# A change to a kernel

A Trainium2 kernel in Tile for eight cores. Each change is traced through the code before it is run; then its result is given, and at the end why.

## The inputs

From the reference program:

~~~python
kernel_name = 'mk_sandwich_d1_jaxref_r8_0d89ff'
~~~

The reference program's inputs, by name, type and shape, before any split over the cores:

~~~text
L0_attn_x: bfloat16 [16, 256, 128]
L0_attn_w_qkv: bfloat16 [128, 384]
L0_attn_w_out: bfloat16 [128, 128]
L0_attn_b_out: bfloat16 [128]
L0_ffn_ln1_w: bfloat16 [2, 128]
L0_ffn_ln1_b: bfloat16 [2, 128]
L0_ffn_ln2_w: bfloat16 [2, 128]
L0_ffn_ln2_b: bfloat16 [2, 128]
L0_ffn_wq: bfloat16 [2, 128, 128]
L0_ffn_wk: bfloat16 [2, 128, 128]
L0_ffn_wv: bfloat16 [2, 128, 128]
L0_ffn_wo: bfloat16 [2, 128, 128]
L0_ffn_bq: bfloat16 [2, 128]
L0_ffn_bk: bfloat16 [2, 128]
L0_ffn_bv: bfloat16 [2, 128]
L0_ffn_bo: bfloat16 [2, 128]
L0_ffn_gate_w: bfloat16 [2, 128, 8]
L0_ffn_gate_b: bfloat16 [2, 8]
L0_ffn_e_w1: bfloat16 [2, 8, 128, 512]
L0_ffn_e_b1: bfloat16 [2, 8, 512]
L0_ffn_e_w2: bfloat16 [2, 8, 512, 128]
L0_ffn_e_b2: bfloat16 [2, 8, 128]
~~~

## The kernel

This version passes the check below. Parts that the changes do not touch are left out, as marked.

~~~python
import concourse.bass as bass
from concourse import mybir
ACT = mybir.ActivationFunctionType
ALU = mybir.AluOpType
AX = mybir.AxisListType
F32 = mybir.dt.float32
BF = mybir.dt.bfloat16
U32 = mybir.dt.uint32
ENG = mybir.EngineType
T = 256
D = 128
NE = 8
SCALE = 8.0 ** -0.5
SHIFT = 16.0
NEG = -1e30
R_LO = 1e-36
R_HI = 1e30
BIG = 1e15
RUN = {0: 128, 1: 224, 2: 288}
NCOL = {"A": 320, "T": 320, "X": 512}
LAT = {"PE": 0.2, "V": 0.14, "A": 0.2, "P": 0.08, "Q": 0.0}
TABLE = 1.28
HANDICAP = {
    "chosen": 0.12,
    "gelu": 1.69,
    "late": 0.23,
    ("exp_stream", 0, 1): 1.48,
    ("exp_stream", 0, 2): 1.41,
    ("exp_stream", 1, 1): 0.35,
    ("gate", 0, 0): 0.04,
    ("gate", 0, 1): 0.03,
    ("gate", 1, 1): 0.04,
    ("score_stream", 1, 0): 0.09,
    ("seq", 0, 0): 0.54,
    ("seq", 0, 1): 0.34,
    ("value_stream", 1, 0): 0.16,
}
class Event:
    def __init__(self, time=None):
        self.time = time
class Slots:
    def __init__(self, n):
        self.freed = [0.0] * n
    @property
    def time(self):
        return self.freed[0] if self.freed else None
    def take(self):
        self.freed.pop(0)
    def free(self, t):
        self.freed.append(t)
        self.freed.sort()
class Order:
    def __init__(self):
        self.streams = []
        self.busy = {}
        self.table = "exp"
    def add(self, stream, key, t=0.0):
        self.streams.append([HANDICAP.get(key, 0.0), t, stream, next(stream)])
    def run(self):
        while self.streams:
            best = None
            for s in self.streams:
                eng, dur, at, evs = s[3]
                eng, _, table = eng.partition(":")
                times = [e.time for e in evs]
                if None in times:
                    continue
                start = self.busy.get(eng, 0.0)
                if table and table != self.table:
                    start += TABLE
                start = max([start, s[1] if at is None else at] + times)
                if best is None or start + s[0] < best[0]:
                    best = start + s[0], start, s, eng, table
            assert best is not None, "streams wait for each other"
            _, start, s, eng, table = best
            dur = s[3][1]
            self.table = table or self.table
            self.busy[eng] = start + dur
            s[1] = start + dur + LAT[eng]
            try:
                s[3] = s[2].send(s[1])
            except StopIteration:
                self.streams.remove(s)
def input_shard_spec():
    cores = ("core_a", "core_b", "hbm")
    return {
        "L0_attn_x": (cores, None, None),
        "L0_ffn_e_w1": (None, cores, None, None),
        "L0_ffn_e_b1": (None, cores, None),
    }
def kernel(tc, ins, outs):
    nc = tc.nc
    out = outs[0]
    g = lambda n: ins["L0_ffn_" + n]
    with tc.sbuf_pool(name="const", bufs=1) as cp, \
         tc.sbuf_pool(name="work", bufs=2) as wp, \
         tc.sbuf_pool(name="res", bufs=1) as rp, \
         tc.psum_pool(name="psA", bufs=2) as psA, \
         tc.psum_pool(name="psP", bufs=1) as psP, \
         tc.psum_pool(name="psM", bufs=3) as psM:
        ident = cp.tile([128, 128], BF, name="ident")
        nc.vector.memset(ident[:], 0.0)
        nc.gpsimd.affine_select(out=ident[:], in_=ident[:], pattern=[[-1, 128]], base=0,
                                channel_multiplier=1, compare_op=ALU.not_equal, fill=1.0)
        def load(name, shape, src, dt=BF):
            t = cp.tile(shape, dt, name=name)
            nc.sync.dma_start(out=t[:], in_=src)
            return t
        tokens = lambda s: ins["L0_attn_x"][s].rearrange("(b p) d -> p b d", b=2)
        xb = [load("xb0", [128, 2, D], tokens(0))]
        wqkv = load("wqkv", [128, 384], ins["L0_attn_w_qkv"][:, :])
        xb.append(load("xb1", [128, 2, D], tokens(1)))
        rows2 = cp.tile([4, D], BF, name="rows2")
        for i, n in enumerate(("ln2_w", "ln2_b")):
            nc.sync.dma_start(out=rows2[2 * i:2 * i + 2, :], in_=g(n)[:, :])
        w1own = load("w1own", [128, 2, 512], g("e_w1")[:, 0, :, :].rearrange("l d f -> d l f"))
        b1own = load("b1own", [1, 2, 512], g("e_b1")[:, 0, :].unsqueeze(0))
        rows1 = cp.tile([6, D], BF, name="rows1")
        for i, n in enumerate(("ln1_w", "ln1_b", "bv")):
            nc.sync.dma_start(out=rows1[2 * i:2 * i + 2, :], in_=g(n)[:, :])
        wl = cp.tile([128, 2, 4, D], BF, name="wl")
        for i, n in enumerate(("wq", "wk", "wv", "wo")):
            nc.sync.dma_start(out=wl[:, :, i, :], in_=g(n)[:, :, :].rearrange("l d e -> d l e"))
        w_out = load("w_out", [128, D], ins["L0_attn_w_out"][:, :])
        brow = cp.tile([128, 5, D], BF, name="brow")
        nc.vector.memset(brow[:], 0.0)
        nc.sync.dma_start(out=brow[0:1, 0, :], in_=ins["L0_attn_b_out"][:].unsqueeze(0))
        bqrow = load("bqrow", [1, 2, D], g("bq")[:, :].unsqueeze(0))
        borow = load("borow", [1, 2, D], g("bo")[:, :].unsqueeze(0))
        gw = load("gw", [128, 2, NE], g("gate_w")[:, :, :].rearrange("l d e -> d l e"))
        gbrow = load("gbrow", [1, 2, NE], g("gate_b")[:, :].unsqueeze(0))
        b2e = load("b2e", [NE, D], g("e_b2")[0, :, :])
        w2 = []
        for l in range(2):
            w2.append(cp.tile([128, NE, 4, D], BF, name=f"w2_{l}"))
            for e0 in range(0, NE, 2):
                nc.sync.dma_start(out=w2[l][:, e0:e0 + 2], in_=g("e_w2")[l, e0:e0 + 2].rearrange("e (p c) d -> p e c d", c=4))
        S_ = slice
        flat = lambda t: t.rearrange("p a b -> p (a b)")
        pmt = lambda shape, dt, name: psM.tile(shape, dt, name=name, tag="m")
        kept = {}
        def keep(name, shape, dt):
            if name not in kept:
                kept[name] = rp.tile(shape, dt, name=name)
            return kept[name]
        cols2 = cp.tile([128, 4], F32, name="cols2")
        cols2b = cp.tile([128, 4], BF, name="cols2b")
        cols1 = cp.tile([128, 6], F32, name="cols1")
        cols1b = cp.tile([128, 6], BF, name="cols1b")
        wf = cp.tile([128, 2, 3, D], BF, name="wf")
        bvc = cp.tile([128, 2], BF, name="bvc")
        w1f = cp.tile([128, NE, 2, 512], BF, name="w1f")
        gwf = cp.tile([128, NE], BF, name="gwf")
        gws = cp.tile([128, NE], F32, name="gws")
        mine = cp.tile([128, 2, 512], BF, name="mine")
        mhalf = cp.tile([128, 2], F32, name="mhalf")
        rcall = cp.tile([128, 6, 32], F32, name="rcall")
        jmask = cp.tile([128, 4, 4, 32], BF, name="jmask")
        ri = cp.tile([128, 4, 32], BF, name="ri")
        cm = cp.tile([128, 4, 32], BF, name="cm")
        cm1 = cp.tile([128, 32], BF, name="cm1")
        e0 = cp.tile([128, 128], BF, name="e0")
        identr = cp.tile([128, 128], BF, name="identr")
        e127 = cp.tile([1, 128], BF, name="e127")
        vblk_t = [cp.tile([128, 32, 36], BF, name=f"vblk{s}") for s in range(2)]
        vblk = [t[:].rearrange("p (i g) c -> p i g c", i=8) for t in vblk_t]
        hTm = [cp.tile([128, T], BF, name=f"hTm{s}") for s in range(2)]
        hsum = [cp.tile([128, 2], F32, name=f"hsum{s}") for s in range(2)]
        econ = cp.tile([128, 2], F32, name="econ")
        oner = cp.tile([1, 128], F32, name="oner")
        ones = cp.tile([128, 128], BF, name="ones")
        flag = cp.tile([128, 16], F32, name="flag")
        flags = cp.tile([128, 8, 16], F32, name="flags")
        causal = cp.tile([128, 4, 4, 32], BF, name="causal")
        sel = cp.tile([16, 4, 4, 32], BF, name="sel")
        iot = cp.tile([128, 2, NE], F32, name="iot")
        b2r = cp.tile([128, NE, D], BF, name="b2r")
        def network(exact):
            order = Order()
            m_slot, s_slot, po_slot, gt_slot = Slots(3), Slots(2), Slots(1), Slots(8)
            ev = {}
            for key in (("exps", 0), ("exps", 1), ("acc", -1)):
                ev[key] = Event(0.0)
            if exact:
                for key in ("wf", "brow", "gwf", "gws"):
                    ev[key,] = Event(0.0)
            def event(*key):
                return ev.setdefault(key, Event())
            def normalize(src, tag, dt=BF, mul=1.0, add=1e-5):
                st = wp.tile([128, 6], F32, name="st", tag="st" + tag)
                mv = wp.tile([128, 2], F32, name="mv", tag="mv" + tag)
                ve = wp.tile([128, 1], F32, name="ve", tag="ve" + tag)
                rs = wp.tile([128, 1], F32, name="rs", tag="rs" + tag)
                cen = wp.tile([128, D], dt, name="cen", tag="cen" + tag)
                yield "V", 0.2, None, ()
                nc.vector.bn_stats(st[:], src)
                t0 = yield "V", 0.08, None, ()
                nc.vector.bn_aggr(mv[:], st[:])
                yield "V", 0.07, None, ()
                nc.vector.tensor_scalar(ve[:], mv[:, 1:2], mul, add, op0=ALU.mult, op1=ALU.add)
                t = yield "P", 0.51, None, ()
                nc.gpsimd.tensor_tensor(rs[:], ve[:], mhalf[:, 0:1], op=ALU.pow)
                yield "V", 0.18, t0, ()
                nc.vector.tensor_scalar(cen[:], src, mv[:, 0:1], None, op0=ALU.subtract)
                return cen, rs, mv, t
            def scaled(cen, rs, tag, at):
                xh = wp.tile([128, D], BF, name="nrm", tag="nrm" + tag)
                yield "V", 0.17, at, ()
                nc.vector.tensor_scalar(xh[:], cen[:], rs[:], None, op0=ALU.mult)
                return xh
            def transposed(xh, tag, out=None, accum=None, finite=False):
                yield "PE", 0.22, None, (m_slot,)
                m_slot.take()
                p = pmt([128, 128], BF, "pT")
                nc.tensor.transpose(p[:], xh, ident[:])
                h = wp.tile([128, 128], BF, name="hT", tag="hT" + tag)[:] if out is None else out
                m_slot.free((yield "V", 0.14, None, ()))
                if finite:
                    nc.vector.tensor_scalar(h, p[:], BIG, -BIG, op0=ALU.min, op1=ALU.max)
                elif accum is None:
                    nc.vector.tensor_copy(h, p[0:h.shape[0], :])
                else:
                    nc.vector.tensor_scalar(h, p[0:h.shape[0], :], 1.0, None, op0=ALU.mult, op1=ALU.add, accum_out=accum)
                return h
            qk = {}
            RS = [S_(32 * q, 32 * q + 32) for q in range(4)]
            def keys_queries(s, h, a, hT, wq, wk, wv, bq, evs):
                tg = f"{s}{h}"
                yield "PE", 0.33 if bq is None else 0.43, None, (m_slot,) + evs
                m_slot.take()
                pqk = pmt([128, 2, 128], F32, "pqk")
                nc.tensor.matmul(pqk[:, 1, :], wk, hT, start=True, stop=True)
                nc.tensor.matmul(pqk[:, 0, :], wq, hT, start=True, stop=bq is None)
                if bq is not None:
                    nc.tensor.matmul(pqk[:, 0, :], bq, e0[:], start=False, stop=True)
                qkT = wp.tile([128, 2, 128], BF, name="qkT", tag="qkT" + tg)
                kb = wp.tile([128, 4, 4, 32], BF, name="kb", tag="kb" + tg)
                m_slot.free((yield "V", 0.33, None, ()))
                nc.vector.tensor_copy(qkT[:], pqk[:])
                event("kq", s, h, a).time = t = yield "V", 0.34, None, ()
                kTb = qkT[:, 1, :].rearrange("d (i r) -> d i r", r=32).unsqueeze(2).broadcast_to([128, 4, 4, 32])
                nc.vector.tensor_tensor(kb[:], kTb, jmask[:], op=ALU.mult)
                qk[s, h] = qkT[:, 0, :], kb
                if exact:
                    event("kq", s, h, a).time = None
                    yield from row_max(s, h, a)
                    event("kq", s, h, a).time = t
                yield "PE", 0.2, t - 0.4, (m_slot,)
                m_slot.take()
                pv = pmt([128, 4, 32], F32, "pv")
                wvj = wv.rearrange("d (g j f) -> d j g f", j=4, f=8)
                for i in range(4):
                    for j in range(4):
                        nc.tensor.matmul(pv[32 * j:32 * j + 32, i, :], hT[:, 32 * i:32 * i + 32], wvj[:, j],
                                         start=True, stop=True, skip_group_check=True)
                vc = wp.tile([128, 4, 4, 8], BF, name="vc", tag="vc" + tg)
                m_slot.free((yield "V", 0.2, None, ()))
                nc.vector.tensor_copy(vc[:].rearrange("p i g f -> p (i g f)"), flat(pv[:]))
                t = yield "P", 0.92, None, ((event("pv", s, 1, a - 1),) if a else ())
                for j in range(4):
                    r = S_(32 * j, 32 * j + 32)
                    nc.gpsimd.tensor_copy(vblk[s][r, 4 * h:4 * h + 4, :, 8 * j:8 * j + 8], vc[r])
                event("v", s, h, a).time = t
            mT = {}
            def row_max(s, h, a):
                mx = wp.tile([128, 2, 16], F32, name="rmx", tag="rmx")
                for hk in range(h + 1):
                    for q in range(4):
                        yield "PE", 1.0, None, (m_slot,) + (() if hk == h else (event("kq", s, 0, a),))
                        m_slot.take()
                        ps = pmt([128, 512], F32, "psm")
                        nc.tensor.matmul(ps[:], qk[s, h][0][RS[q], :], qk[s, hk][1][RS[q]].rearrange("p i j r -> p (i j r)"),
                                         start=True, stop=hk != h)
                        if hk == h:
                            nc.tensor.matmul(ps[:], ident[:], causal[:].rearrange("p i j r -> p (i j r)"), start=False, stop=True)
                        m_slot.free((yield "V", 0.6, None, ()))
                        nc.vector.tensor_reduce(mx[:, hk, 4 * q:4 * q + 4], ps[:].rearrange("p (i j r) -> p j i r", i=4, j=4),
                                                axis=AX.XY, op=ALU.max)
                yield "V", 0.5, None, ()
                if h:
                    nc.vector.tensor_tensor(mx[:, 0], mx[:, 0], mx[:, 1], op=ALU.max)
                mb = wp.tile([128, 2, 16], BF, name="rmb", tag="rmb")
                nc.vector.tensor_copy(mb[:, 0], mx[:, 0])
                nc.vector.tensor_tensor(mb[:, 1], mx[:, 0], mb[:, 0], op=ALU.subtract)
                yield "PE", 0.3, None, (m_slot,)
                m_slot.take()
                p = pmt([16, 2, 128], BF, "pmT")
                for k in range(2):
                    nc.tensor.transpose(p[:, k, :], mb[:, k, :], ident[:])
                mT[s, h] = wp.tile([16, 2, 128], BF, name="rmT", tag=f"rmT{s}{h}")
                m_slot.free((yield "V", 0.3, None, ()))
                nc.vector.tensor_copy(mT[s, h][:], p[:])
            def less_max(d, q, s, h, c0):
                for k in range(2 if exact else 0):
                    nc.tensor.matmul(d, sel[:, q].rearrange("h j r -> h (j r)"), mT[s, h][:, k, c0:128], start=False, stop=k == 1,
                                     skip_group_check=True)
            tiles, pes = {}, {}
            UNITS = [("A", 0), ("A", 1), ("T", 0), ("X", 0), ("T", 1), ("X", 1)]
            def score_stream(s, a):
                for kind, p in UNITS:
                    hk, hq = {"A": (0, 0), "T": (1, 1), "X": (0, 1)}[kind]
                    t = yield "PE", 0.5, None, (s_slot, event("kq", s, hk, a), event("kq", s, hq, a))
                    s_slot.take()
                    kb, qT = qk[s, hk][1], qk[s, hq][0]
                    ps = psA.tile([128, 2, 512], F32, name="ps", tag="S")
                    both = [(ps[:, z, :], 2 * p + z) for z in range(2)]
                    last = not exact
                    if kind == "X":
                        for i in range(4):
                            for d, q in both:
                                d = d[:, 128 * i:128 * i + 128]
                                nc.tensor.matmul(d, flat(kb[RS[q], i]), qT[RS[q], :], start=True, stop=last, skip_group_check=True)
                                less_max(d, q, s, 1, 0)
                    else:
                        for d, q in both:
                            nc.tensor.matmul(d[:, 0:128], flat(ri[RS[q]]), flat(cm[RS[q]]), start=True, stop=False,
                                             skip_group_check=True)
                        for i in range(4):
                            for d, q in both:
                                nc.tensor.matmul(d[:, 32 * i:32 * i + 32], flat(kb[RS[q], i]), qT[RS[q], 32 * i:32 * i + 32],
                                                 start=False, stop=last, skip_group_check=True)
                        for d, q in both:
                            less_max(d[:, 0:128], q, s, hq, 0)
                        for i, c in RUN.items():
                            for d, q in both:
                                d = d[:, c:c + 128 - 32 * (i + 1)]
                                nc.tensor.matmul(d, flat(kb[RS[q], i]), qT[RS[q], 32 * (i + 1):128], start=True, stop=last,
                                                 skip_group_check=True)
                                less_max(d, q, s, hq, 32 * (i + 1))
                    tiles[s, kind, p] = ps
                    event("s", s, kind, p, a).time = t
            def exp_stream(s, a):
                for kind, p in UNITS:
                    n = NCOL[kind]
                    t = yield "A:exp", 0.06 + 2 * n * 0.833e-3, None, (event("s", s, kind, p, a), event("exps", a))
                    pe = wp.tile([128, 2, n], BF, name="pe" + kind, tag="pe" + kind, bufs=4)
                    nc.scalar.activation(pe[:], tiles[s, kind, p][:, :, 0:n], ACT.Exp, bias=0.0 if exact else -SHIFT, scale=SCALE)
                    pes[s, kind, p] = pe
                    s_slot.free(t)
                    event("e", s, kind, p, a).time = t
            pos = {}
            def value_stream(s, a):
                for h in range(2):
                    for p in range(2):
                        need = [event("e", s, k, p, a) for k in ("A" if h == 0 else "TX")] + [event("v", s, h, a)]
                        if h == 1 and p == 0:
                            need.append(event("o", s, 0, a))
                        if h == 0 and p == 0:
                            need.append(po_slot)
                        t = yield "PE", 0.3 + 0.22 * h, None, need
                        if h == 0 and p == 0:
                            po_slot.take()
                            pos[s] = psP.tile([128, 2, 4, 36], F32, name="po", tag="po", padded_shape=[128, 2, 4, 64])
                        po = pos[s]
                        for z in range(2):
                            q = 2 * p + z
                            for i in range(4 * h + 4):
                                for c in range(4):
                                    k = i - 4 * h
                                    if k > c:
                                        continue
                                    if k < 0:
                                        m = pes[s, "X", p][:, z, 128 * i + 32 * c:][:, 0:32]
                                    else:
                                        c0 = 32 * k if k == c else RUN[k] + 32 * (c - k - 1)
                                        m = pes[s, "A" if h == 0 else "T", p][:, z, c0:c0 + 32]
                                    nc.tensor.matmul(po[32 * c:32 * c + 32, h, q, :], m, vblk[s][:, i, q, :],
                                                     start=(i == 0), stop=(k == c), skip_group_check=True)
                    event("pv", s, h, a).time = t
            def project(s, h, a, wo, brow_ap, evs):
                yield "V", 0.17, None, (event("pv", s, h, a),)
                po = pos[s][:, h]
                rc = rcall[:, 2 * a + s, 16 * h:16 * h + 16].rearrange("p (g j) -> p g j", j=4)
                nc.vector.reciprocal(rc, po[:, :, 32:36])
                o = wp.tile([128, 4, 4, 8], BF, name="o", tag=f"o{s}{h}")
                t = yield "V", 0.2, None, ()
                nc.vector.tensor_tensor(o[:], po[:, :, 0:32].rearrange("p g (j f) -> p g j f", f=8),
                                        rc.unsqueeze(3).broadcast_to([128, 4, 4, 8]), op=ALU.mult)
                event("o", s, h, a).time = t
                if h == 1:
                    po_slot.free(t)
                oT = yield from transposed(o[:].rearrange("p g j f -> p (g j f)"), f"o{s}{h}", finite=not exact)
                yield "PE", 0.33, None, (m_slot,) + evs
                m_slot.take()
                pj = pmt([128, D], F32, "pj")
                nc.tensor.matmul(pj[:], e0[:], brow_ap, start=True, stop=False)
                nc.tensor.matmul(pj[:], oT, wo, start=False, stop=True)
                return pj
            def prepare():
                def columns(rows, n, f, bf, at):
                    yield "PE", 0.15, None, (m_slot, Event(at))
                    m_slot.take()
                    pt = pmt([128, n], BF, "pt")
                    nc.tensor.transpose(pt[:], rows[:], ident[0:n, 0:n])
                    t = yield "V", 0.16, None, ()
                    nc.vector.tensor_copy(f[:], pt[:])
                    nc.vector.tensor_copy(bf[:], pt[:])
                    m_slot.free(t)
                yield from columns(rows2, 4, cols2, cols2b, 4.0)
                m = []
                for l in range(2):
                    m.append(cp.tile([128, 128], BF, name=f"mfold{l}"))
# ... lines 403 to 405 left out
                for l in range(2):
                    yield "PE", 0.53, None, (m_slot, Event(5.0))
                    m_slot.take()
                    pw = pmt([128, 512], F32, "pw")
                    nc.tensor.matmul(pw[:], e127[:], b1own[:, l, :], start=True, stop=False)
                    yield "PE", 0.53, order.busy["PE"], ()
                    nc.tensor.matmul(pw[:], m[l][:], w1own[:, l, :], start=False, stop=True)
                    t = yield "A", 0.48, None, ()
                    nc.scalar.copy(mine[:, l, :], pw[:])
# ... lines 415 to 427 left out
                m_slot.take()
                pb = pmt([128, 2], F32, "pb")
                for l in range(2):
                    nc.tensor.matmul(pb[:, l:l + 1], wl[:, l, 2, :], cols1b[:, 2 + l:3 + l], start=True, stop=True)
# ... lines 432 to 436 left out
                m_slot.take()
                pb = pmt([1, 4, D], F32, "pb")
                for l in range(2):
                    nc.tensor.matmul(pb[:, l, :], bvc[:, l:l + 1], wl[:, l, 3, :], start=True, stop=True)
# ... lines 441 to 447 left out
                m_slot.take()
                pg = pmt([128, NE], F32, "pgw")
                nc.tensor.matmul(pg[:], m[0][:], gw[:, 0, :], start=True, stop=False)
                nc.tensor.matmul(pg[:], e127[:], gbrow[:, 0, :], start=False, stop=True)
                t = yield "V", 0.1, None, ()
                nc.vector.tensor_copy(gwf[:], pg[:])
# ... lines 454 to 456 left out
                m_slot.take()
                pg = pmt([128, NE], F32, "pgs")
                nc.tensor.matmul(pg[:], m[1][:], gw[:, 1, :], start=True, stop=False)
                nc.tensor.matmul(pg[:], e127[:], gbrow[:, 1, :], start=False, stop=True)
                t = yield "V", 0.1, None, ()
                nc.vector.tensor_scalar(gws[:], pg[:], 1.0 / T, None, op0=ALU.mult)
                m_slot.free(t)
                event("gws").time = t
            def top2(wa, wb, va, vb_, p, n, meanwhile=None):
                d = wp.tile([p, n], F32, name="d", tag=f"d{p}")
                yield "V", 0.08, None, ()
                nc.vector.tensor_tensor(d[:], vb_, va, op=ALU.subtract)
                ex = wp.tile([p, n], F32, name="ex", tag=f"ex{p}")
                t = yield "P", 0.35 + 0.16 * n, None, ()
                if meanwhile:
                    order.add(meanwhile, "chosen", t - 0.6)
                nc.gpsimd.tensor_tensor(ex[:], econ[0:p, 0:n], d[:], op=ALU.pow)
                dn = wp.tile([p, n], F32, name="dn", tag=f"dn{p}")
                yield "V", 0.07, None, ()
# ... lines 476 to 480 left out
            def token_gate(s):
                hT = hTm[s]
                yield "PE", 0.2, None, (m_slot, event("hm", s, 0, 0), event("hm", s, 1, 0), event("gwf"))
                m_slot.take()
                pg = pmt([128, 2, NE], F32, "pg")
                for b in range(2):
                    nc.tensor.matmul(pg[:, b, :], hT[:, 128 * b:128 * b + 128], gwf[:], start=True, stop=True)
                lg = wp.tile([128, 2, NE], F32, name="lg", tag="lg")
                m_slot.free((yield "V", 0.1, None, ()))
                nc.vector.tensor_copy(lg[:], pg[:])
                mx = wp.tile([128, 2, 8], F32, name="mx", tag="mx")
                ix = wp.tile([128, 2, 8], U32, name="ix", tag="ix")
                yield "V", 0.16, None, ()
                for b in range(2):
                    nc.vector.max(mx[:, b, :], lg[:, b, :])
                ww = wp.tile([128, 2, 2], F32, name="ww", tag="ww")
                xf = wp.tile([128, 2, 2], F32, name="xf", tag="xf")
                eq = [wp.tile([128, 2, NE], F32, name="eq", tag=f"eq{k}") for k in range(2)]
                def chosen():
                    yield "V", 0.16, None, ()
                    for b in range(2):
                        nc.vector.max_index(ix[:, b, :], mx[:, b, :], lg[:, b, :])
                    yield "V", 0.08, None, ()
                    nc.vector.tensor_copy(xf[:], ix[:, :, 0:2])
                    t = yield "V", 0.18, None, ()
                    for k in range(2):
                        nc.vector.tensor_tensor(eq[k][:], iot[:], xf[:, :, k:k + 1].broadcast_to([128, 2, NE]), op=ALU.is_equal)
                    event("eq", s).time = t
                yield from top2(ww[:, :, 0], ww[:, :, 1], mx[:, :, 0], mx[:, :, 1], 128, 2, chosen())
                cw = wp.tile([128, 2, NE], F32, name="cw", tag=f"cw{s}")
                yield "V", 0.18, None, (event("eq", s),)
# ... lines 512 to 516 left out
                cwb = wp.tile([128, 2, NE], BF, name="cwb", tag="cwb")
# ... lines 518 to 521 left out
                m_slot.take()
                pt = pmt([NE, 2, 128], BF, "pcw")
                for b in range(2):
                    nc.tensor.transpose(pt[:, b, :], cwb[:, b, :], ident[:])
                cwT = wp.tile([NE, 2, 128], BF, name="cwT", tag="cwT")
                m_slot.free((yield "V", 0.2, None, ()))
                nc.vector.tensor_copy(cwT[:], pt[:])
                yield "PE", 0.3, None, (m_slot,)
                m_slot.take()
                pb = pmt([128, 2, D], F32, "pb2")
                for b in range(2):
                    nc.tensor.matmul(pb[:, b, :], cwT[:, b, :], b2e[:], start=True, stop=True)
                t = yield "V", 0.4, None, (event("u", s, 0, 0), event("u", s, 1, 0))
                ub = wp.tile([128, 2, D], F32, name="ub", tag=f"ub{s}")
# ... lines 536 to 541 left out
            def up_stream(jobs):
                for n, (s, w1e, evs) in enumerate(jobs):
# ... lines 544 to 548 left out
                    pu = psA.tile([128, 4, T], F32, name="pu", tag="S")
                    gt = wp.tile([128, 4, T], BF, name="gt", tag="gt", bufs=8)
# ... lines 551 to 557 left out
            def gelu(gt, pu, gt_ev, last):
                t = yield "A:gelu", 0.91, None, ()
                nc.scalar.activation(gt[:], pu[:], ACT.Gelu)
                s_slot.free(t)
                gt_ev.time = t
                if last:
                    event("exps", 2).time = t
            def down_stream(jobs):
                for n, (s, w2e, weights, evs, done) in enumerate(jobs):
# ... lines 567 to 570 left out
                    w = w2e()
                    py = pmt([128, 2, D], F32, "py")
                    ts = []
                    for b in range(2):
# ... lines 575 to 582 left out
            def accumulate(s, py, weights, evs, done, acc_ev):
                for b in range(2):
                    t = yield "V", 0.27, None, evs if b == 0 else ()
                    if b == 0:
                        acc = wp.tile([128, 2, D], F32, name="acc", tag=f"acc{s}")
                    nc.vector.scalar_tensor_tensor(acc[:, b, :], py[:, b, 0:D], weights(b), res["u", s, b],
                                                   op0=ALU.mult, op1=ALU.add)
                    res["u", s, b] = acc[:, b, :]
                    if done:
                        event("u", s, b, done).time = t
                m_slot.free(t)
                acc_ev.time = t - LAT["V"]
            def token_jobs(s):
                ups, downs = [], []
                for e in range(NE):
                    ups.append((s, lambda e=e: (lambda c: w1f[:, e, 0, c::4]), [event("hm", s, 0, 0), event("hm", s, 1, 0)]))
                    downs.append((s, lambda e=e: (lambda c: w2[0][:, e, c, :]), lambda b, e=e: res["cw", s][:, b, e:e + 1],
                                  [event("cw", s)] + ([event("ub", s)] if e == NE - 1 else []), 1 if e == NE - 1 else 0))
                return ups, downs
            def seq_gate(s):
                yield "PE", 0.25, None, (m_slot, event("hm", s, 0, 1), event("hm", s, 1, 1), event("gws"))
                m_slot.take()
                pl = pmt([1, NE], F32, "pl")
                for h in range(2):
                    nc.tensor.matmul(pl[:], hsum[s][:, h:h + 1], gws[:], start=(h == 0), stop=(h == 1))
                mx = wp.tile([1, 8], F32, name="smx", tag="smx")
                ix = wp.tile([1, 8], U32, name="six", tag=f"six{s}")
                yield "V", 0.08, None, ()
                nc.vector.max(mx[:], pl[:])
                t = yield "V", 0.08, None, ()
                nc.vector.max_index(ix[:], mx[:], pl[:])
                m_slot.free(t)
                res["ix", s] = ix
                event("ix", s).time = t + 0.6
                pk = wp.tile([1, 2], F32, name="pk", tag="pk")
                yield from top2(pk[:, 0:1], pk[:, 1:2], mx[:, 0:1], mx[:, 1:2], 1, 1)
                yield "PE", 0.15, None, (m_slot,)
                m_slot.take()
                pp = pmt([128, 2], F32, "pp")
                nc.tensor.matmul(pp[:], oner[:], pk[:], start=True, stop=True)
                pks = wp.tile([128, 2], F32, name="pks", tag=f"pks{s}")
# ... lines 624 to 628 left out
            def seq_moe(s, h):
# ... lines 630 to 636 left out
                pu = psA.tile([128, 8, 128], F32, name="pu", tag="S")
                gt = wp.tile([128, 8, 128], BF, name="gt", tag="gt", bufs=8)
# ... lines 639 to 648 left out
                m_slot.take()
                py = pmt([128, 2, D], F32, "py")
                for k, e in enumerate(res["e", s]):
                    if k:
                        t = yield "PE", 0.5, order.busy["PE"], ()
                    for c in range(4):
                        nc.tensor.matmul(py[:, k, :], gt[:, 4 * k + c, :], w2[1][:, bass.ds(e, 1), c, :].rearrange("p a d -> p (a d)"),
                                         start=(c == 0), stop=False)
                    nc.tensor.matmul(py[:, k, :], e0[:], b2r[:, bass.ds(e, 1), :].rearrange("p a d -> p (a d)"), start=False, stop=True)
                gt_slot.free(t)
                for k in range(2):
                    t = yield "V", 0.27, None, (event("pks", s), event("u", s, h, 2))
                    acc = wp.tile([128, D], F32, name="acc", tag=f"sacc{s}{h}")
# ... lines 662 to 667 left out
            def half(s, h):
# ... lines 669 to 675 left out
                pjs = wp.tile([128, D], F32, name="pjs", tag="pjs" + tg)
                m_slot.free((yield "V", 0.2, None, ()))
                nc.vector.tensor_copy(pjs[:], pj[:])
                st = wp.tile([128, 6], F32, name="st", tag="st" + tg)
                mv = wp.tile([128, 2], F32, name="mva", tag="mva" + tg)
                ve = wp.tile([128, 1], F32, name="ve", tag="ve" + tg)
                rs = wp.tile([128, 1], F32, name="rsa", tag="rsa" + tg)
# ... lines 683 to 688 left out
                yield "P", 0.51, None, ()
                nc.gpsimd.tensor_tensor(rs[:], ve[:], mhalf[:, 0:1], op=ALU.pow)
                xs = keep(f"xs{tg}", [128, D], F32)
                yield "V", 0.26, None, ()
# ... lines 693 to 726 left out
            def late(s, h, xs, xc, mv, rs, mu):
                tg = f"{s}{h}"
                ve = wp.tile([128, 1], F32, name="vel", tag="vel" + tg)
                ru = wp.tile([128, 1], F32, name="ru", tag="ru" + tg)
                off = wp.tile([128, 1], F32, name="off", tag="off" + tg)
                yield "V", 0.07, None, ()
                nc.vector.tensor_scalar(ve[:], mu[:, 1:2], 1e-5, None, op0=ALU.add)
                yield "P", 0.7, None, ()
                nc.gpsimd.tensor_tensor(ru[:], ve[:], mhalf[:, 0:1], op=ALU.pow)
                nc.gpsimd.tensor_tensor(off[:], mv[:, 0:1], rs[:], op=ALU.mult)
                u = keep(f"u_{tg}", [128, D], F32)
                x1 = keep(f"x1_{tg}", [128, D], F32)
                t = yield "V", 0.4, None, ()
                nc.vector.tensor_scalar(u[:], xc[:], ru[:], None, op0=ALU.mult)
                nc.vector.tensor_scalar(x1[:], xs[:], off[:], None, op0=ALU.subtract)
                res["u", s, h], res["x1", s, h] = u[:], x1[:]
                event("x1", s, h).time = t
            def send(s):
                need = [event("y", s, 0), event("y", s, 1)]
                if s == 0 and not exact:
                    need.append(event("bad"))
                yield "P", 0.6, None, need
                every = [keep(f"every{s}{h}", [128, 8, D], BF) for h in range(2)]
                pieces = [(every[h], kept[f"y{s}{h}"]) for h in range(2)]
                if s == 0 and not exact:
                    pieces.append((flags, flag))
                with tc.collective(replica_groups=[list(range(8))], shared_outs=[t[:] for t, _ in pieces], sems=len(pieces)) as cc:
                    for sem, (t, mine) in zip(cc.sems, pieces):
                        cc.remote_dma_broadcast_einops(t[:], mine[:], remote_sem=sem, repeat="R p f -> S p R f")
                    for sem, (t, mine) in zip(cc.sems, pieces):
                        cc.wait_inc(sem, 16, acquire=[t[:]])
                for h in range(2):
                    nc.sync.dma_start(out=out[:, :, :].rearrange("(r s) (b p) d -> s b p r d", s=2, b=2)[s, h], in_=every[h][:])
            def check():
                ok = wp.tile([128, 192], F32, name="rok", tag="rok")
                r = rcall[:].rearrange("p a b -> p (a b)")
                yield "V", 0.25, None, [event("o", s, 1, 2) for s in range(2)]
                nc.vector.tensor_scalar(ok[:], r, R_LO, R_HI, op0=ALU.max, op1=ALU.min)
                yield "V", 0.3, None, ()
                nc.vector.tensor_tensor(ok[:], ok[:], r, op=ALU.not_equal)
                bad = wp.tile([128, 1], F32, name="rbad", tag="rbad")
                yield "V", 0.3, None, ()
                nc.vector.tensor_reduce(bad[:], ok[:], axis=AX.X, op=ALU.max)
                badb = wp.tile([128, 16], BF, name="rbadb", tag="rbadb")
# ... lines 771 to 773 left out
                m_slot.take()
                p = pmt([128, 16], F32, "pbad")
                nc.tensor.matmul(p[:], ones[:], badb[:], start=True, stop=True)
                t = yield "V", 0.1, None, ()
# ... lines 778 to 780 left out
            def fold(name, n, view, axis):
                t = cp.tile([128, n], F32, name=name)
                nc.vector.tensor_reduce(t[:], view, axis=axis, op=ALU.add)
                return t
            def constants():
                yield "V", 0.35, None, ()
                nc.vector.memset(cm1[:], 0.0)
                nc.vector.memset(mhalf[:], -0.5)
                nc.vector.memset(e0[:], 0.0)
                nc.vector.memset(e0[0:1, :], 1.0)
                yield "P", 0.7, 0.9, ()
                for q in range(4):
                    nc.gpsimd.affine_select(out=cm1[32 * q:32 * q + 32], in_=cm1[32 * q:32 * q + 32], pattern=[[1, 32]], base=0,
                                            channel_multiplier=-1, compare_op=ALU.is_ge, fill=NEG)
                yield "V", 0.2, 0.9, ()
                jm = fold("jm", 4, ident[:].rearrange("p (g j f) -> p j g f", g=4, j=4), AX.XY)
                yield "A", 0.6, 1.7, ()
                nc.scalar.copy(jmask[:], jm[:].unsqueeze(1).unsqueeze(3).broadcast_to([128, 4, 4, 32]))
                yield "V", 0.4, 1.1, ()
                rr = fold("rr", 32, ident[:].rearrange("p (q r) -> p r q", q=4), AX.X)
                jr = fold("jr", 4, ident[:].rearrange("p (q r) -> p q r", q=4), AX.X)
                yield "P", 0.3, 1.6, ()
                nc.gpsimd.affine_select(out=identr[:], in_=ident[:], pattern=[[0, 128]], base=-127,
                                        channel_multiplier=1, compare_op=ALU.not_equal, fill=-1.0)
                nc.gpsimd.memset(identr[:, 127:128], 0.0)
                event("identr").time = 2.2
                yield "A", 0.4, 2.0, ()
                nc.scalar.copy(ri[:], rr[:].unsqueeze(1).broadcast_to([128, 4, 32]))
                nc.scalar.copy(cm[:], cm1[:].unsqueeze(1).broadcast_to([128, 4, 32]))
                yield "V", 0.2, 1.6, ()
                nc.vector.memset(e127[:], 0.0)
                nc.vector.memset(e127[:, 127:128], 1.0)
                yield "P", 1.0, 1.9, ()
                nc.gpsimd.memset(vblk_t[0][:], 0.0)
                yield "A", 0.2, 3.0, ()
                nc.scalar.copy(vblk_t[0][:, :, 32:36], jr[:].unsqueeze(1).broadcast_to([128, 32, 4]))
                yield "P", 1.0, 4.8, ()
                nc.gpsimd.memset(vblk_t[1][:], 0.0)
                yield "A", 0.2, 6.0, ()
                nc.scalar.copy(vblk_t[1][:, :, 32:36], jr[:].unsqueeze(1).broadcast_to([128, 32, 4]))
                yield "P", 0.6, 11.0, ()
                for t, n in zip(hTm, hsum):
                    nc.gpsimd.memset(t[96:128, :], 1.0)
                    nc.gpsimd.memset(n[96:128, :], 128.0)
                yield "P", 0.1, 12.0, ()
                nc.gpsimd.iota(iot[:], pattern=[[0, 2], [1, NE]], base=0, channel_multiplier=0,
                               allow_small_or_imprecise_dtypes=True)
                yield "V", 0.2, 12.0, ()
                nc.vector.memset(econ[:], 2.718281828459045)
                nc.vector.memset(oner[:], 1.0)
                nc.vector.memset(ones[:], 1.0)
                yield "P", 0.9, 18.0, ()
                nc.gpsimd.memset(b2r[:], 0.0)
                nc.sync.dma_start(out=b2r[0:1], in_=g("e_b2")[1:2, :, :])
            with tc.manual_schedule(engines={ENG.PE, ENG.Activation, ENG.DVE, ENG.Pool}):
                if not exact:
                    order.add(constants(), "const", 0.3)
                    order.add(prepare(), "prepare")
                    order.add(check(), "check")
                for s in range(2):
                    for h in range(2):
                        order.add(half(s, h), ("half", s, h))
                def attend(stream, s, a):
                    yield from stream(s, a)
                    if a < 2:
                        add_attention(stream, s, a + 1)
                def add_attention(stream, s, a):
                    order.add(attend(stream, s, a), (stream.__name__, s, a))
                for s in range(2):
                    for stream in (score_stream, exp_stream, value_stream):
                        add_attention(stream, s, 0)
                    order.add(token_gate(s), ("gate", s, 0))
                    order.add(seq_gate(s), ("gate", s, 1))
                    order.add(send(s), "send")
                    for h in range(2):
                        order.add(seq_moe(s, h), ("seq", s, h))
                ups, downs = (sum(x, []) for x in zip(token_jobs(0), token_jobs(1)))
                order.add(up_stream(ups), "up")
                order.add(down_stream(downs), "down")
                order.run()
        network(False)
        worst = cp.tile([1, 1], F32, name="worst")
        worsti = cp.tile([1, 1], mybir.dt.int32, name="worsti")
        nc.vector.tensor_reduce(worst[:], flags[0:1].rearrange("p r f -> p (r f)"), axis=AX.X, op=ALU.max)
        nc.vector.tensor_copy(worsti[:], worst[:])
        with tc.If(nc.values_load(worsti[:], min_val=0, max_val=128) > 0):
            nc.vector.memset(causal[:], 0.0)
            nc.gpsimd.affine_select(out=causal[:], in_=causal[:], pattern=[[-32, 4], [0, 4], [-1, 32]], base=0,
                                    channel_multiplier=1, compare_op=ALU.is_ge, fill=NEG)
            nc.vector.memset(sel[:], 0.0)
            nc.gpsimd.affine_select(out=sel[:], in_=sel[:], pattern=[[-4, 4], [-1, 4], [0, 32]], base=0,
                                    channel_multiplier=1, compare_op=ALU.not_equal, fill=-1.0)
            network(True)
~~~

## The check

Each version is built for the chip and then run in the instruction-level simulator with its race detector on. The run must end, and the outputs must be finite and agree with the reference within bounds. A version can fail by a data race, a semaphore race, a deadlock, NaN or inf, wrong values, a read of memory that it has not written, or a refusal by the build. The simulator fills memory that was never written with NaN and refuses most reads of bytes that still belong to an earlier tile. Tile gives a tile its slot at its first write; tiles of one tag take their slots in the order in which the code first writes them, while other ready work may be reordered; a deadlock over slots is found when the kernel is built. The race detector takes semaphore waits and drains, with what follows from them, as order. Queue order serves between TensorE's matmuls and transposes, except in the row-tile case below; on another engine it does not order a compute instruction's write after an earlier compute instruction's read, whatever the distance. It also counts as data races, when nothing orders them, two engines on one PSUM bank and 32-partition quadrant, reads included; two matmuls from different row tiles of one tiling mode into one bank and quadrant; and two Pool instructions in which different Q7 cores both read or both write the same 16 partitions, the cores being counted from each operand's start partition. A wait on an engine's compute instruction covers its earlier compute instructions. Most reads of SBUF or PSUM bytes last written under another tensor's name are refused, padding included.

## Change 1, to the kernel above

~~~diff
--- before.py
+++ after.py
@@ -14,7 +14,7 @@
 SHIFT = 16.0
 NEG = -1e30
 R_LO = 1e-36
-R_HI = 1e30
+R_HI = 1e-30
 BIG = 1e15
 RUN = {0: 128, 1: 224, 2: 288}
 NCOL = {"A": 320, "T": 320, "X": 512}
~~~

### Trace

1. The diff has one hunk: `R_HI` goes from `1e30` to `1e-30`. It is read once, in `check()`, as the immediate of the `ALU.min` in the `tensor_scalar` from `rcall` into `ok`. No buffer, bank, semaphore, tag, shape or index changes.

2. Is `rcall` wholly written before `check` reads it? `rc = rcall[:, 2 * a + s, 16 * h:16 * h + 16]` with a = 0..2, s = 0..1, h = 0..1 covers all 6 × 32 columns. The order waits on `event("o", s, 1, 2)` for both s, and reader and writer are both on VectorE, under waits that Tile generates. Nothing moved here.

3. What does the clamp now give? `r` is the reciprocal of a sum of `exp(SCALE * score - 16)`. With scores near 0, a row with one key gives r near 8.9e6, and with 256 keys near 3.5e4. `max(r, 1e-36)` leaves r, and `min(.., 1e-30)` gives 1e-30. The `not_equal` is therefore 1.0 in every ordinary column, where the old bound gave 0. `bad` is 1 on all 128 partitions.

4. Does the flag overflow its bound? `ones` (128 × 128) times `badb` sums at most 128 ones, so an entry is 128. Lines 771 to 773 and 778 to 780 are left out, so the exact copy is not visible. `values_load(worsti[:], min_val=0, max_val=128)` admits 128, and 128 > 0 takes the `tc.If`.

5. Can cores disagree? `pieces.append((flags, flag))` broadcasts every core's flag to all eight, and each core reduces all eight of its `flags` entries. All eight enter the branch, so the second pair of collectives has all its peers.

6. The branch was built before as well, so space, slots and operand legality do not change. What changes is that `network(True)` executes. Are its inputs written? `causal` and `sel` are memset and then selected at the branch head. `wf`, `brow`, `gwf`, `gws`, `vblk_t`, `hTm`, `w1f` and `b2r` are `bufs=1` constants from the first pass, kept under the same names.

7. Are the maxima right? In `row_max`, `causal` keeps `p - 32*i - r >= 0`, that is query not before key, and fills `NEG` elsewhere. It is added only for `hk == h`; for h = 1, hk = 0 every key is earlier. `mx[:, hk, 4*q:4*q+4]` holds heads 4q + j. `sel` is -1 where `p - 4*q - j` is 0, so `less_max` subtracts head 4q + j. The maximum travels as two bf16 parts, and the bias is 0.0. Sums are near 1 or above and no NaN arises.

8. Do the column widths match? RUN for i = 0 is 128, width 96, with `c0 = 32`, so 128 - 32 = 96. For i = 1 it is 224, width 64, and for i = 2 it is 288, width 32, ending at 320. They match `NCOL`. X uses c0 = 0 and width 128 for each i, ending at 512.

9. Does `less_max` collide by row tile? `sel[:, q]` and `mT` start at partition 0 with 16 rows, while `kb[RS[q], i]` starts at 32q with 32 rows, into the same bank. For q = 1 the row starts are 32 and 0. The Trainium skill's PSUM page says different row tiles of one tiling mode in one bank and quadrant collide. Whether a 16-row operand counts as the 32-row mode is not fixed by the printed lines, nor does the Trainium skill say. This stays an open risk, repeated for q = 1, 2, 3.

10. In `row_max` itself, the 32-row matmul is followed by `ident` over 128 rows. These are different modes, each q has its own `psm` tile, and queue order holds.

11. Is the second write of `out` ordered? `every` is declared in `shared_outs`, so Tile sees the earlier output DMA's read of it, and both DMAs to `out` are tracked. `pieces` then holds only the two `every` tiles. The output finally holds the exact path's result, the same softmax with another shift.

12. `half`, `seq_moe`, `up_stream`, `down_stream` and parts of others are partly left out; their exact branches cannot be traced in full.

13. The forecast is that the fallback always runs and recomputes the same answer. The riskiest new access is the 16-row `less_max` write beside the 32-row score write, which would be a data race if both count as one mode. The values close through steps 7 and 8, so a pass is somewhat likelier than that race.

Verdict before the run: it passes the check (chance of passing: 57 in 100).

### Result

The version failed with a data race.

~~~text
concourse.bass_interp.WorkerRaceCondition: Worker process crashed during simulation: 1 (exit code 1), 2 (exit code 1), 3 (exit code 1), 4 (exit code 1), 5 (exit code 1), 6 (exit code 1), 7 (exit code 1), 8 (exit code 1)
Worker 1 raised bass_rust.PsumBankConflict: PSUM bank conflict (core 0): PE WRITE(ps_3501) and the earlier PE WRITE(ps_3501) both use PSUM bank 1, partitions 0-31, and nothing orders them: the earlier instruction is PE instruction #3954 and engine PE is only synchronized with PE instructions through #3896. PSUM collision: two Tensor Engine matmuls from different row tiles (stationary operands at SBUF partitions 32 and 0, tiling mode 32x128) write the same PSUM bank quadrant (partitions 0-127 and 0-127) without ordering. The PE array runs different row tiles of one tiling mode concurrently; on  [cut]
Prior Instruction I-3511 :  PE Matmult out=[dt.float32@ps_3501_set+608:[[1024, 128], [1, 32]]] in=[dt.bfloat16@qkT_3391_set+8288:[[256, 32], [1, 32]], dt.bfloat16@kb_3392_set+16768:[[512, 32], [1, 128]]] start_tensor_calc=False stop_tensor_calc=False tile_size=(32, 128) tile_position=(32, 0) ldweights=False  layer=timed_kernel
Current Instruction I-3514 :  PE Matmult out=[dt.float32@ps_3501_set+512:[[1024, 128], [1, 128]]] in=[dt.bfloat16@rmT_3464_set:[[256, 16], [1, 128]], dt.bfloat16@sel_195_set+128:[[512, 16], [1, 128]]] start_tensor_calc=False stop_tensor_calc=False tile_size=(32, 128) tile_position=(0, 0) ldweights=False  layer=timed_kernel
Prior Instruction Traceback:
File "kernel.py", line 873, in kernel
network(True)
File "kernel.py", line 860, in network
order.run()
File "kernel.py", line 81, in run
s[3] = s[2].send(s[1])
File "kernel.py", line 844, in attend
yield from 
~~~

## Trying a fix

Step 9 found it: I-3511 is the q = 1, i = 3 score write from rows 32-63; I-3514 is `less_max` from `sel`'s 16 rows, counted as 32x128 at row 0, same bank. Zero-padding `sel` and `mT` to 128 rows changes that mode, as `ident` does in `row_max`.

~~~diff
--- before.py
+++ after.py
@@ -173,5 +173,5 @@
         flags = cp.tile([128, 8, 16], F32, name="flags")
         causal = cp.tile([128, 4, 4, 32], BF, name="causal")
-        sel = cp.tile([16, 4, 4, 32], BF, name="sel")
+        sel = cp.tile([128, 4, 4, 32], BF, name="sel")
         iot = cp.tile([128, 2, NE], F32, name="iot")
         b2r = cp.tile([128, NE, D], BF, name="b2r")
@@ -288,7 +288,8 @@
                 for k in range(2):
                     nc.tensor.transpose(p[:, k, :], mb[:, k, :], ident[:])
-                mT[s, h] = wp.tile([16, 2, 128], BF, name="rmT", tag=f"rmT{s}{h}")
+                mT[s, h] = wp.tile([128, 2, 128], BF, name="rmT", tag=f"rmT{s}{h}")
                 m_slot.free((yield "V", 0.3, None, ()))
-                nc.vector.tensor_copy(mT[s, h][:], p[:])
+                nc.vector.memset(mT[s, h][:], 0.0)
+                nc.vector.tensor_copy(mT[s, h][0:16], p[:])
             def less_max(d, q, s, h, c0):
                 for k in range(2 if exact else 0):
~~~

Both operands of `less_max` now span 128 rows, the form that `row_max` already writes after 32-row matmuls. Rows 16 to 127 are zero: the select fills only where p = 4q + j, at most 15, and `mT` is memset first. Bytes per partition stay the same, and no slot is added. The remaining risk is a second fault in the rest of the fallback, whose left-out lines cannot be traced; that weighs moderately against a pass. Chance of passing: 80 in 100.

The patched version passed the check.

The run confirms that 128-row operands end the conflict and that the executed fallback completes within bounds; the patched version was not run on a chip. The patch cures the fault: `less_max` now uses the whole array, so it no longer shares a mode with the scores. `R_HI` is kept. The two hunks passed together, neither proven alone.

## Why change 1 failed

Two matmuls from different row tiles of one tiling mode may not write one bank and quadrant unless something other than queue order separates them. The rule is the check's and stands on the Trainium skill's PSUM page. For q = 0 both operands start at partition 0, so that pair was clean. Before the edit the likely protection was that the `tc.If` was not taken: the same `less_max` lines were built but not executed.

The hazard is real on a chip: that page reports error 1004 from four fp32 columns per matmul, and these have 32 and 128. This kernel on a chip: not run.

The trace in hindsight. Step 9 found the pair and then left it open: whether a 16-row operand counts as the 32-row mode "is not fixed by the printed lines". The rest of that sentence is too strong, for the answer can be inferred. The TensorE page says that the row mask selects 32-row strips of the array, and that the row tile follows from where the operands start, at 0, 32, 64 or 96. A 16-row operand starting at 0 therefore takes strip 0 in the 32-row mode. `sel = cp.tile([16, 4, 4, 32], ...)` next to `RS[q]` settles it for q = 1, 2, 3.

Step 13 then ranked "a pass is somewhat likelier", although steps 3 to 5 had already shown that the branch executes. A collision on an executed path outranks clean values in steps 7 and 8. Step 3's figures recount correctly for scores near 0, and its conclusion holds for any r above 1e-30. Step 10's `ident` matmul is in the 128-row mode; it stands unchanged in the patched version, whose `less_max` takes the same form.

To carry over. When a change makes a previously untaken branch run, check the start partition of every matmul pair that writes one PSUM bank. An operand of 32 rows or fewer occupies the 32-row strip where it starts, and two different row tiles of one tiling mode, whatever its height, may not write one bank and quadrant without a wait or an explicit drain that orders them.
